# A change to a kernel

A Trainium2 kernel in raw Bass. Each change is traced through the code before it is run; then its result is given, and at the end why.

## The inputs

The reference program's inputs, by name, type and shape:

~~~text
L0_attn_x: float32 [4, 512, 512]
L0_attn_wq: float32 [512, 4096]
L0_attn_wk: float32 [512, 1024]
L0_attn_wv: float32 [512, 1024]
L0_attn_wo: float32 [4096, 512]
L0_ffn_weight: float32 [512, 512]
L0_ffn_scale_param: float32 [512]
L0_c: float32 [4, 512]
L0_wmod: float32 [512, 3072]
L1_attn_Wq: float32 [512, 512]
L1_attn_bq: float32 [512]
L1_attn_Wk: float32 [512, 512]
L1_attn_bk: float32 [512]
L1_attn_Wv: float32 [512, 512]
L1_attn_bv: float32 [512]
L1_attn_Wo: float32 [512, 512]
L1_attn_bo: float32 [512]
L1_ffn_route_w: float32 [8, 512]
L1_ffn_A: float32 [8, 16, 512]
L1_ffn_Bw: float32 [8, 512, 16]
L1_c: float32 [4, 512]
L1_wmod: float32 [512, 3072]
~~~

## The kernel

This version passes the check below. Parts that the changes do not touch are left out, as marked.

~~~python
from contextlib import ExitStack
import numpy as np
import concourse.bass as bass
from concourse import mybir
F32 = mybir.dt.float32
F32R = mybir.dt.float32r
BF16 = mybir.dt.bfloat16
I32 = mybir.dt.int32
ALU = mybir.AluOpType
ACT = mybir.ActivationFunctionType
AX = mybir.AxisListType
P = 128
B, T, D = 4, 512, 512
KT = D // P
HB = 2
NT = HB * T // P
TT = T // P
# ... lines 18 to 26 left out
LANES = 32
# ... lines 28 to 80 left out
class QkvWeights:
# ... lines 82 to 94 left out
    def his(self, act):
        act.wait_ge(self.b_came, 48)
        for i in QKV_ORDER:
            act.wait_ge(self.came[i], 16)
            for k in range(KT):
                self.nc.scalar.copy(self.wh[:, i, k], self.raw[:, i, k]).then_inc(self.hi, 1)
# ... lines 101 to 148 left out
class GroupWeights:
# ... lines 150 to 171 left out
    def split_hi(self, what, i):
        raw, hi, lo = self.parts(what, i)
        return self.nc.scalar.copy(hi, raw)
    def split_lo(self, what, i, engine=None):
# ... lines 176 to 178 left out
def stage_first(nc, held, a, half, weights):
    with Stage(nc, f"ln{half}") as st:
# ... lines 181 to 186 left out
        pT = [st.ps(f"pT{i}", [P, T]) for i in range(HB * KT)]
        stat_done, newton = st.sem("stat_done"), st.sem("newton")
        xn_done, turned, scaled = (st.sem(n) for n in ("xn_done", "turned", "scaled"))
# ... lines 190 to 195 left out
        if half == 0:
            cT, ec = st.sb("cT", [P, KT, 2 * B]), st.sb("ec", [P, KT, 2 * B])
            wm = [st.sb(f"wm{i}", [P, KT, D]) for i in range(2)]
            pM = pT[HB * KT - 2:]
            kept = [st.sb(f"kept{i}", [P, D]) for i in range(2)]
            summed = pT[HB * KT - 3][:, 0:2 * KT * B].rearrange("p (i m b) -> p i m b", i=2, b=B)
# ... lines 202 to 208 left out
        with nc.Block() as block:
# ... lines 210 to 291 left out
            def _(pe):
                def turn(b):
                    for j in range(TT):
                        pe.wait_ge(xn_done, b * TT + j + 1)
                        for k in range(KT):
                            mm = pe.transpose(pT[b * KT + k][:, j * P:(j + 1) * P], xn[:, b * TT + j, k * P:(k + 1) * P],
                                              held.ident)
                    mm.then_inc(turned, 1)
                if half == 0:
                    pe.wait_ge(ident_in, 16)
                    pe.wait_ge(silu_done, 1)
                    for i in range(2):
                        pe.wait_ge(wm_in[i], 16)
                        for k in range(KT):
                            mm = pe.matmul(pM[i][k * LANES:(k + 1) * LANES, :], held.silu[:, k, 0, :], wm[i][:, k, :], start=True, stop=True)
                        mm.then_inc(mod_full, 1)
                turn(0)
                if half == 0:
                    for i in range(2):
                        pe.wait_ge(mod_kept, i + 1)
                        for m in range(KT):
                            mm = pe.matmul(summed[:, i, m], kept[i][:, m * P:(m + 1) * P], held.pick, start=True, stop=True)
                        mm.then_inc(mod_summed, 1)
                    pe.wait_ge(mod_done, 2)
                turn(1)
            @block.scalar
            def _(act):
# ... lines 319 to 331 left out
                if half == 0:
                    for i in range(2):
                        act.wait_ge(mod_full, i + 1)
                        nc.scalar.copy(kept[i][:], pM[i][:]).then_inc(mod_kept, 1)
                for b in range(HB):
                    act.wait_ge(turned, b + 1)
                    if half == 0 and b == 0:
                        act.wait_ge(mod_done, 2)
                    for k in range(KT):
                        i = b * KT + k
                        nc.scalar.activation(hf[:, i, :], pT[i][:], ACT.Identity,
                                             bias=held.modh[:, 0, 0, k, b:b + 1],
                                             scale=held.modh[:, 0, 1, k, b:b + 1]).then_inc(scaled, 1)
                    for k in range(KT):
                        act.wait_ge(scaled, b * KT + k + 1)
                        nc.scalar.copy(hh[:, k, b * T:(b + 1) * T], hf[:, b * KT + k, :]).then_inc(act_hi, 1)
# ... lines 348 to 351 left out
NH = UNITS * R0
KEYS_AT = [None] + [R0 * (u - 1) + (u > 1) for u in range(1, UNITS)]
VALUES_AT = [None] + [R0 * (u - 1) + 2 for u in range(1, UNITS)]
STEP_KINDS = [[(kind, at.index(n)) for kind, at in (("K", KEYS_AT), ("V", VALUES_AT)) if n in at]
              + [("Q", n + 2)] * (n + 2 < NH) for n in range(NH)]
STEP_KINDS[0].reverse()
PROJ = [("K", 0), ("Q", 0), ("V", 0), ("Q", 1)] + [p for step in STEP_KINDS for p in step]
STEP_PROJ = [[PROJ.index(p) for p in step] for step in STEP_KINDS]
ROPE = [e for e, (kind, _) in enumerate(PROJ) if kind != "V"]
# ... lines 361 to 369 left out
def weight_splits():
# ... lines 371 to 373 left out
    for gr in range(GB - 1):
        n0 = 2 * R0 * gr
        used = lambda kind, i: PROJ.index((kind, i))
        at[n0 + 2].append(("kv", 0, gr + 1, used("K", 2 * gr + 1)))
# ... lines 378 to 380 left out
        for i in range(R0):
            at[n0 + 8 + i].append(("o", i, gr + 1, 4 * (4 * gr + 2 + i // 2) + 3))
    return at
SPLITS = weight_splits()
SPLIT_LIST = [s for step in SPLITS for s in step]
LATER = [(0, 2), (0, 5), (1, 2), (1, 5), (0, 3), (0, 4), (1, 0), (1, 1), (1, 3), (1, 4)]
NGATE = 4
LATER_AT = 55
STEP_OF = [0] * 4 + [n for n, step in enumerate(STEP_PROJ) for e in step]
def stage_groups(nc, held, a, wts, half):
    QS = HD ** -0.5
    with Stage(nc, f"gqa{half}") as st:
        hh, hl, x, y = held.hh, held.hl, held.x, held.y
        kh = [st.sb(f"kh{b}", [P, T], F32R) for b in range(2)]
        kl = [st.sb(f"kl{b}", [P, T], F32R) for b in range(2)]
        vt = held.gate[:, 0, :]
        vh = [st.sb(f"vh{b}", [P, T], F32R) for b in range(2)]
        vl = [st.sb(f"vl{b}", [P, T], F32R) for b in range(2)]
        qh = [st.sb(f"qh{i}", [P, T], F32R) for i in range(2)]
        ql = [st.sb(f"ql{i}", [P, T], F32R) for i in range(2)]
        rot = [x[:, TT + i, :] for i in range(2)]
        full = [x[:, TT + 2 + i, :] for i in range(2)]
        prob = [st.sb(f"prob{i}", [P, 10 * P]) for i in range(2)]
        pth, ptl = st.sb("pth", [P, 2, 10 * P], F32R), st.sb("ptl", [P, 2, 10 * P], F32R)
        oh = [st.sb(f"oh{i}", [P, 2, T], F32R) for i in range(2)]
        ol = [st.sb(f"ol{i}", [P, 2, T], F32R) for i in range(2)]
        nmax = [st.sb(f"nmax{i}", [P, TT]) for i in range(2)]
        den = [st.sb(f"den{i}", [P, TT]) for i in range(2)]
        rden = [st.sb(f"rden{i}", [P, TT]) for i in range(2)]
        pj = st.ps("pj", [P, T])
# ... lines 411 to 416 stand in the diff
        rotated, cosed = st.sem("rotated"), st.sem("cosed")
        v_out, v_turned, v_hi, v_lo = st.sem("v_out"), st.sem("v_turned"), st.sem("v_hi"), st.sem("v_lo")
        sined, roped, rope_hi, rope_lo = st.sem("sined"), st.sem("roped"), st.sem("rope_hi"), st.sem("rope_lo")
        s_full, max_done, exp_done = st.sem("s_full"), st.sem("max_done"), st.sem("exp_done")
        recip, normed = st.sem("recip"), st.sem("normed")
        pt_full, pt_hi, pt_lo = st.sem("pt_full"), st.sem("pt_hi"), st.sem("pt_lo")
        o_full, o_hi, o_lo = st.sem("o_full"), st.sem("o_hi"), st.sem("o_lo")
        w_full, w_added = st.sem("w_full"), st.sem("w_added")
        w_hi, w_lo = st.sem("w_hi"), st.sem("w_lo")
        x_back = st.sem("x_back")
        chunk_in, chunk_full, chunk_kept, chunk_summed, chunk_left = (st.sem(n) for n in (
            "chunk_in", "chunk_full", "chunk_kept", "chunk_summed", "chunk_left"))
        gate_step, gate_turned, gate_left = st.sem("gate_step"), st.sem("gate_turned"), st.sem("gate_left")
        sign_in, scale_step = st.sem("sign_in"), st.sem("scale_step")
        rows_out, gate_in = st.sem("rows_out"), st.sem("gate_in")
        later = LATER if half == 0 else []
        if later:
            gT = st.sb("gT", [P, NGATE, B, KT])
            NG = NGATE * B * KT
            gwork = st.sb("gwork", [P, 2 * NG])
            gabs, gsgn = gwork[:, 0:NG], gwork[:, NG:]
            kept = [wts.raw_kv[:, i].rearrange("p k n -> p (k n)") for i in range(2)]
            grow = gwork[0:NG, :]
            sp_scale, row_scale = st.sb("sp_scale", [P, KT]), st.sb("row_scale", [P, KT])
        bank = [pj] * len(PROJ)
        bank[1], bank[2], bank[4] = pO, pW, pW
        NTILES = NH // 2 * TT
        first_gated, first_new, first_stat, newton = (st.sem(n) for n in ("first_gated", "first_new", "first_stat", "newton"))
        stats = st.sb("stats", [P, TT, 6])
        var, half_var, step = (st.sb(n, [P, TT]) for n in ("var", "half_var", "step"))
        NEWTON = 3
        FIRST_ADDED = NTILES - 2 * TT
        def wbank(d):
            return pO if d % TT == 1 or d == NTILES - 1 else pW
        def split_no(what, i, group):
# ... lines 452 to 459 stand in the diff
            @block.sync
            def _(sp):
                wts.load_o(sp, wo_in, 0)
                if later:
                    sp.dma_start(sp_scale[:], a["scale_param"]).then_inc(sign_in, 16)
                for i in range(GB - 1):
                    if i:
                        sp.wait_ge(w_lo, last_split(("q", "kv"), i))
                    wts.load_qkv(sp, qkv_in, i + 1)
                    sp.wait_ge(w_lo, last_split(("o",), i))
                    wts.load_o(sp, wo_in, i + 1)
                sp.wait_ge(w_lo, last_split(("q", "kv"), GB - 1))
                if not later:
                    sp.wait_ge(v_turned, UNITS)
                    load_gates(sp, held, a, 0, half, gate_in)
                for j, (l, c) in enumerate(later):
                    if j == 6:
                        sp.wait_ge(w_lo, last_split(("o",), GB - 1))
                        sp.dma_start(wts.raw_o[:], a["w_sign"].rearrange("(k p) n -> p k n", p=P)).then_inc(sign_in, 16)
                    if j:
                        sp.wait_ge(chunk_full, j)
                    sp.dma_start(wts.raw_q[:], a["wmod0" if l == 0 else "wmod1"][:, c * D:(c + 1) * D].rearrange("(k p) n -> p k n", p=P)
                                 ).then_inc(chunk_in, 16)
                    if j == 7:
                        sp.wait_ge(rows_out, 16)
                        sp.wait_ge(v_turned, UNITS)
                        load_gates(sp, held, a, 0, half, gate_in)
                    if j == 6:
                        sp.wait_ge(gate_left, 1)
                        sp.dma_start(a["gates"].rearrange("g b (m p) -> (g b m) p", p=P), grow).then_inc(rows_out, 16)
# ... lines 490 to 496 left out
            def _(pe):
                def free(e):
                    kind, i = PROJ[e]
                    if kind == "V":
                        pe.wait_ge(v_out, i + 1)
                    else:
                        pe.wait_ge(cosed, ROPE.index(e) + 1)
                def project(e):
                    kind, i = PROJ[e]
# ... lines 506 to 516 left out
                    for k in range(KT):
# ... lines 518 to 523 left out
                        for wp, hp in ((wh, hh), (wh, hl), (wl, hh)):
                            mm = pe.matmul(bank[e][:], wp, hp[:, k, t], start=(n == 0), stop=(n == 3 * KT - 1))
                            n += 1
                    mm.then_inc(proj_full, 1)
                def turn_values(u):
                    pe.wait_ge(v_out, u + 1)
                    if u:
                        pe.wait_ge(pt_lo, 3 * (R0 * u - 2) + 2)
                    for j in range(TT):
                        mm = pe.transpose(pT[1][:, j * P:(j + 1) * P], vt[:, j * P:(j + 1) * P], held.ident)
                    mm.then_inc(v_turned, 1)
                def scores(n):
                    u, r = n // R0, n % 2
                    q, k = PROJ.index(("Q", n)), PROJ.index(("K", u))
                    def part(i, parts):
                        s, c = S_AT[i]
                        t, wide = slice(i * P, (i + 1) * P), max((i + 1) * P, NARROW)
                        for m in parts:
                            qp, kp = ((qh, kh), (qh, kl), (ql, kh))[m]
                            mm = pe.matmul(pS[s][:, c:c + wide], qp[r][:, t], kp[u % 2][:, 0:wide], start=(m == 0), stop=(m == 2))
                        return mm
                    def drained(s):
                        if n:
                            pe.wait_ge(max_done, 4 * (n - 1) + S_MAXES[s])
                    pe.wait_ge(rope_hi, ROPE.index(q) + 1)
                    pe.wait_ge(rope_lo, ROPE.index(k) + 1)
                    drained(0)
                    part(1, (0, 1))
                    drained(1)
                    part(0, (0, 1))
                    pe.wait_ge(rope_lo, ROPE.index(q) + 1)
                    part(1, (2,)).then_inc(s_full, 1)
                    part(0, (2,))
                    part(2, (0, 1, 2)).then_inc(s_full, 1)
                    drained(2)
                    if n >= 3:
                        pe.wait_ge(o_lo, (n - 1) // 2 * 2)
                    part(3, (0, 1, 2)).then_inc(s_full, 1)
                def turn(n, jobs):
# ... lines 563 to 570 stand in the diff
                            pe.wait_ge(v_lo, 1)
# ... lines 572 to 578 stand in the diff
                    u, m, last = 2 * p // R0, 0, 3 * len(blocks) - 1
                    for j, chunk, at, src, w in blocks:
                        pe.wait_ge(pt_lo, 3 * (2 * p + 1) + chunk + 1)
                        v = slice(j * P, (j + 1) * P)
                        for vp, pp in ((vh, pth), (vh, ptl), (vl, pth)):
                            mm = pe.matmul(out[:, :, at:at + w], vp[u % 2][:, v], pp[:, :, src:src + w], start=(m == 0), stop=(m == last))
                            m += 1
                    mm.then_inc(o_full, 1)
                def weigh_early(p):
                    if p == 0:
                        pe.wait_ge(cosed, 2)
                    else:
                        pe.wait_ge(w_added, TT * (p - 1) + 2)
                    pe.wait_ge(v_lo, 2 * p // R0 + 1)
                    weigh(p, early, [(0, 0, 0, PT_OFF[0], 2 * P), (1, 1, P, PT_OFF[1], P)])
                def weigh_late(p):
                    pe.wait_ge(max_done, 4 * min(2 * p + 3, NH))
                    weigh(p, late, [(0, 0, 0, PT_OFF[0] + 2 * P, 2 * P), (1, 1, 0, PT_OFF[1] + P, 2 * P),
                                    (2, 2, 0, PT_OFF[2], 2 * P), (3, 2, P, PT_OFF[3], P)])
                def out_proj(d):
                    pair, i = d // TT, d % TT
                    if d == 0:
                        free(4)
                    if i == 0:
                        pe.wait_ge(o_lo, 2 * pair + 2)
                        pe.wait_ge(w_lo, split_no("o", (2 * pair + 1) % R0, pair // (R0 * HB // 2)))
                    before = [f for f in range(max(0, d - TT), d) if wbank(f) is wbank(d)]
                    if before:
                        pe.wait_ge(w_added, before[-1] + 1)
                    t = slice(i * P, (i + 1) * P)
                    m = 0
                    for h in (2 * pair, 2 * pair + 1):
                        for op, wp in ((oh, wts.oh), (oh, wts.ol), (ol, wts.oh)):
                            mm = pe.matmul(wbank(d)[:], op[pair % 2][:, h % 2, t], wp[:, h % R0, :], start=(m == 0), stop=(m == 5))
                            m += 1
                    mm.then_inc(w_full, 1)
                def modulate(j):
                    n = LATER_AT + j
                    if j < len(later):
                        free(max(e for e in range(len(PROJ)) if bank[e] is pj and STEP_OF[e] <= n))
                        if j:
                            pe.wait_ge(chunk_kept, j)
                        pe.wait_ge(chunk_in, 16 * (j + 1))
                        for k in range(KT):
                            mm = pe.matmul(pj[k * LANES:(k + 1) * LANES, :], held.silu[:, k, later[j][0], :], wts.raw_q[:, k, :],
                                           start=True, stop=True)
                        mm.then_inc(chunk_full, 1)
                    if j:
                        pe.wait_ge(chunk_kept, j)
                        pe.wait_ge(pt_lo, 3 * min(n, NH - 1) + 3)
                        if j > 1:
                            pe.wait_ge(chunk_left, j - 1)
                        if j == NGATE + 1:
                            pe.wait_ge(gate_step, 5)
                            pe.transpose(pT[0][0:NGATE * B * KT, T - P:], gT[:].rearrange("p g b m -> p (g b m)"), held.ident).then_inc(gate_turned, 1)
                        for m in range(KT):
                            mm = pe.matmul(pT[0][:, m * B:(m + 1) * B], kept[(j - 1) % 2][:, m * P:(m + 1) * P], held.pick, start=True, stop=True)
                        mm.then_inc(chunk_summed, 1)
                for e in range(4):
                    project(e)
                turn_values(0)
                scores(0)
                for n in range(NH):
                    if n == 0:
# ... lines 643 to 659 stand in the diff
                    if n % 2 == 0:
                        if p:
                            out_proj(TT * (p - 1))
                            out_proj(TT * (p - 1) + 1)
                        if later and n >= LATER_AT:
                            modulate(n - LATER_AT)
                        if p:
                            out_proj(TT * (p - 1) + 2)
                    else:
                        weigh_early(p)
                        if p:
                            out_proj(TT * (p - 1) + 3)
                        weigh_late(p)
                        if later and n >= LATER_AT:
                            modulate(n - LATER_AT)
                for d in range(NTILES - TT, NTILES):
                    if later and d % 2:
                        modulate(len(later) - (NTILES - 1 - d) // 2)
                    out_proj(d)
            @block.scalar
            def _(act):
                def leave(e):
                    kind, i = PROJ[e]
                    act.wait_ge(proj_full, e + 1)
                    if kind == "V":
                        if i:
                            act.wait_ge(v_turned, i)
                        nc.scalar.copy(vt[:], bank[e][:]).then_inc(v_out, 1)
                        return
                    r = ROPE.index(e)
                    if r >= 2:
                        act.wait_ge(rope_lo, r - 1)
                    scale = QS if kind == "Q" else 1.0
                    nc.scalar.mul(rot[r % 2][0:64, :], bank[e][64:128, :], scale).then_inc(rotated, 1)
                    nc.scalar.mul(rot[r % 2][64:128, :], bank[e][0:64, :], scale).then_inc(rotated, 1)
                def value_his(u):
                    act.wait_ge(v_turned, u + 1)
                    if u >= 2:
                        act.wait_ge(o_full, R0 * (u - 1))
                    nc.scalar.copy(vh[u % 2][:], pT[1][:]).then_inc(v_hi, 1)
                def exps(n):
                    r = n % 2
                    for s, tiles in enumerate(S_OF):
                        act.wait_ge(max_done, 4 * n + S_MAXES[s])
                        if n >= 2 and s == 0:
                            act.wait_ge(recip, n - 1)
                        for i in tiles:
                            p = prob[r][:, P_OFF[i]:P_OFF[i] + (i + 1) * P]
                            ins = nc.scalar.activation(p, p, ACT.Exp, scale=-1.0,
                                                       bias=nmax[r][:, i:i + 1], accum_out=den[r][:, i:i + 1])
                        ins.then_inc(exp_done, 1)
                def pt_his(n, ks):
                    for k in ks:
                        act.wait_ge(pt_full, 3 * n + k + 1)
# ... lines 714 to 720 stand in the diff
                        act.wait_ge(w_full, TT * (p - 1))
                    nc.scalar.copy(oh[p % 2][:, :, part * HALF_T:(part + 1) * HALF_T], (early, late)[part]).then_inc(o_hi, 1)
                def keep(j):
                    act.wait_ge(chunk_full, j + 1)
                    if j >= 2:
                        act.wait_ge(chunk_summed, j - 1)
                    nc.scalar.copy(kept[j % 2], pj[:]).then_inc(chunk_kept, 1)
                def weight_his(n):
                    for what, i, group, user in SPLITS[n]:
                        if what != "o":
                            act.wait_ge(qkv_in, 32 * group)
                            act.wait_ge(proj_full, user + 1)
                        else:
                            act.wait_ge(wo_in, 16 * (group + 1))
                            if user is not None:
                                act.wait_ge(w_full, user + 1)
                        wts.split_hi(what, i).then_inc(w_hi, 1)
                for e in range(4):
                    leave(e)
                value_his(0)
                exps(0)
                for n in range(NH):
# ... lines 743 to 749 stand in the diff
                        exps(n + 1)
                    if n == NH - 2:
# ... lines 752 to 763 stand in the diff
                        if 0 <= n - LATER_AT < len(later):
                            keep(n - LATER_AT)
                        weight_his(n)
                    else:
                        output_hi(n // 2, 0)
                        weight_his(n)
                        output_hi(n // 2, 1)
                        if 0 <= n - LATER_AT < len(later):
                            keep(n - LATER_AT)
                for j in range(NH - LATER_AT, len(later)):
                    keep(j)
            @block.vector
            def _(dve):
                def leave(e):
                    kind, i = PROJ[e]
                    if kind == "V":
                        return
                    r = ROPE.index(e)
                    dve.wait_ge(rotated, 2 * r + 2)
                    scale = QS if kind == "Q" else 1.0
                    nc.vector.scalar_tensor_tensor(full[r % 2][:], bank[e][:], scale, held.cosT, ALU.mult,
                                                   ALU.mult).then_inc(cosed, 1)
                def value_los(u):
                    dve.wait_ge(v_hi, u + 1)
                    nc.vector.tensor_tensor(vl[u % 2][:], pT[1][:], vh[u % 2][:].bitcast(F32), ALU.subtract).then_inc(v_lo, 1)
                def rope_parts(e):
                    kind, i = PROJ[e]
                    if kind == "V":
                        return
                    r = ROPE.index(e)
                    dve.wait_ge(roped, r + 1)
                    if kind == "Q" and i >= 2:
                        dve.wait_ge(s_full, 3 * (i - 1))
                    if kind == "K" and i >= 2:
                        dve.wait_ge(s_full, 3 * R0 * (i - 1))
                    dst = kh[i % 2] if kind == "K" else qh[i % 2]
                    nc.vector.tensor_copy(dst[:], full[r % 2][:]).then_inc(rope_hi, 1)
                def maxes(n):
                    r = n % 2
                    if n >= 2:
                        dve.wait_ge(exp_done, 3 * (n - 1))
                        dve.wait_ge(pt_full, 3 * (n - 1))
                    for s, tiles in enumerate(S_OF):
                        dve.wait_ge(s_full, 3 * n + s + 1)
                        for i in tiles:
                            w, c = (i + 1) * P, S_AT[i][1]
                            nc.vector.tensor_tensor_reduce(prob[r][:, P_OFF[i]:P_OFF[i] + w], pS[s][:, c:c + w],
                                                           held.mask[:, T - w:T], -1.0, LARGEST, ALU.add, ALU.min,
                                                           nmax[r][:, i:i + 1]).then_inc(max_done, 1)
                def pt_los(n, ks):
# ... lines 814 to 820 stand in the diff
                    t = slice(part * HALF_T, (part + 1) * HALF_T)
                    nc.vector.tensor_tensor(ol[p % 2][:, :, t], (early, late)[part], oh[p % 2][:, :, t].bitcast(F32),
                                            ALU.subtract).then_inc(o_lo, 1)
                def norms(n):
                    dve.wait_ge(exp_done, 3 * n + 3)
                    nc.vector.reciprocal(rden[n % 2][:], den[n % 2][:]).then_inc(recip, 1)
                    dve.wait_ge(recip, n + 1)
                    for i in range(TT):
                        p = prob[n % 2][:, P_OFF[i]:P_OFF[i] + (i + 1) * P]
                        ins = nc.vector.tensor_scalar(p, p, rden[n % 2][:, i:i + 1], None, ALU.mult)
                    ins.then_inc(normed, 1)
                def add(d):
                    dve.wait_ge(w_full, d + 1)
                    if d >= TT:
                        dve.wait_ge(w_added, d - TT + 1)
                    j = (d // (2 * TT)) % HB * TT + d % TT
                    nc.vector.tensor_tensor(y[:, j, :], wbank(d)[:], y[:, j, :], ALU.add).then_inc(w_added, 1)
                links = [0]
                def link(ins):
                    links[0] += 1
                    ins.then_inc(newton, 1)
                    dve.wait_ge(newton, links[0])
                def first_residual(j):
                    dve.wait_ge(first_gated, j + 1)
                    nc.vector.tensor_tensor(held.x[:, j, :], held.x[:, j, :], y[:, j, :], ALU.add).then_inc(first_new, 1)
                    dve.wait_ge(first_new, j + 1)
                    nc.vector.bn_stats(stats[:, j, :], held.x[:, j, :]).then_inc(first_stat, 1)
                def first_norm():
                    for j in range(TT):
                        dve.wait_ge(first_stat, j + 1)
# ... lines 851 to 862 left out
                def modulation(j):
                    l, c = later[j]
                    dve.wait_ge(chunk_summed, j + 1)
                    got = pT[0][:, 0:KT * B].rearrange("p (m b) -> p m b", b=B)
                    if j == NGATE:
                        dve.wait_ge(gate_turned, 1)
                        nc.vector.tensor_copy(grow, pT[0][0:NGATE * B * KT, T - P:]).then_inc(gate_left, 1)
                    if j < NGATE:
                        nc.vector.tensor_copy(gT[:, j].rearrange("p b m -> p m b"), got).then_inc(chunk_left, 1)
                    else:
                        ci = (0, 1, 3, 4).index(c)
                        nc.vector.tensor_scalar(held.modT[:, l, ci], got, float(ci % 2), None, ALU.add).then_inc(chunk_left, 1)
                    if j == NGATE - 1:
                        g = gT[:].rearrange("p g b m -> p (g b m)")
                        dve.wait_ge(chunk_left, NGATE)
                        nc.vector.scalar_tensor_tensor(gabs, g, -1.0, g, ALU.mult, ALU.max).then_inc(gate_step, 1)
                        nc.vector.tensor_scalar(gsgn, g, 0.0, 2.0, ALU.is_ge, ALU.mult).then_inc(gate_step, 1)
                        dve.wait_ge(gate_step, 2)
                        nc.vector.tensor_scalar_max(gabs, gabs, 0.25).then_inc(gate_step, 1)
                        nc.vector.tensor_scalar_add(gsgn, gsgn, -1.0).then_inc(gate_step, 1)
                        dve.wait_ge(gate_step, 4)
                        nc.vector.tensor_tensor(g, gabs, gsgn, ALU.mult).then_inc(gate_step, 1)
                def sign_scale():
                    dve.wait_ge(sign_in, 32)
                    nc.vector.tensor_reduce(row_scale[:], wts.raw_o[:], AX.X, ALU.add, apply_absolute_value=True).then_inc(scale_step, 1)
                    dve.wait_ge(scale_step, 1)
                    nc.vector.tensor_scalar(row_scale[:], row_scale[:], 1.0 / D, 1e-8, ALU.mult, ALU.max).then_inc(scale_step, 1)
                    dve.wait_ge(scale_step, 2)
                    nc.vector.tensor_tensor(row_scale[:], row_scale[:], sp_scale[:], ALU.mult).then_inc(scale_step, 1)
                leave(0)
                leave(1)
                rope_parts(0)
                rope_parts(1)
                leave(3)
                value_los(0)
                rope_parts(3)
                maxes(0)
                norms(0)
                for n in range(NH):
# ... lines 902 to 908 stand in the diff
                        maxes(n + 1)
                    for e in step_e(n, 1):
                        rope_parts(e)
                    if n == 0:
                        rope_parts(STEP_PROJ[0][0])
                    if n + 1 < NH:
# ... lines 915 to 926 stand in the diff
                        value_los(n // R0 + 1)
                    p = n // 2
                    if n % 2:
                        output_lo(p, 0)
                    if p:
                        add(TT * (p - 1) + 3 * (n % 2))
                    for e in step_e(n, 0) if n else STEP_PROJ[0][1:]:
                        rope_parts(e)
                    if n % 2:
                        output_lo(p, 1)
                    elif p:
                        add(TT * (p - 1) + 1)
                    if later and n > LATER_AT:
                        modulation(n - LATER_AT - 1)
                        if n == NH - 2:
                            sign_scale()
                    if n % 2 == 0 and p:
                        add(TT * (p - 1) + 2)
                    if n == NH - 2:
                        first_residual(0)
                        first_residual(1)
                first_norm()
                for d in range(NTILES - TT, NTILES):
                    if later and d % 2:
                        modulation(len(later) - 1 - (NTILES - 1 - d) // 2)
                    add(d)
            @block.gpsimd
            def _(pool):
                def rope(e):
                    kind, i = PROJ[e]
# ... lines 957 to 962 left out
                    pool.wait_ge(cosed, r + 1)
                    nc.gpsimd.tensor_tensor(full[r % 2][:], full[r % 2][:], rot[r % 2][:], ALU.add).then_inc(roped, 1)
                def rope_lo_part(e):
                    kind, i = PROJ[e]
# ... lines 967 to 970 left out
                    hi, lo = (kh[i % 2], kl[i % 2]) if kind == "K" else (qh[i % 2], ql[i % 2])
# ... lines 972 to 988 left out
                pool.wait_ge(w_added, FIRST_ADDED)
# ... lines 990 to 992 left out
def stage_middle(nc, held, a, hf, signs, qkv, gates, later, kd0, half):
    with Stage(nc, f"mid{half}") as st:
# ... lines 995 to 1002 left out
        pT = [st.ps(f"pT{k}", [P, T]) for k in range(KT)]
# ... lines 1004 to 1006 left out
        xn_done, turned, scaled, h_hi, h_lo = (st.sem(n) for n in ("xn_done", "turned", "scaled", "h_hi", "h_lo"))
# ... lines 1008 to 1035 left out
        def item_bank(n):
            return pT[n % KT] if n < NI or n // KT == NI // KT + 1 else pF[n % KT]
        with nc.Block() as block:
# ... lines 1039 to 1065 left out
            def _(pool):
# ... lines 1067 to 1093 left out
                pool.wait_ge(turned, 2 * HB)
# ... lines 1095 to 1187 left out
            def _(pe):
                def turn(i):
                    b = batch(i)
                    into = pT
                    if i == LAST:
                        into = pF
                        pe.wait_ge(z_done, NT)
                    elif i:
                        pe.wait_ge(scaled, i * KT)
                    for j in range(TT):
                        if i == LAST:
                            pe.wait_ge(last_xn, j + 1)
                        else:
                            pe.wait_ge(xn_done, i * TT + j + 1)
                        for k in range(KT):
                            mm = pe.transpose(into[k][:, j * P:(j + 1) * P], y[:, b * TT + j, k * P:(k + 1) * P], held.ident)
                    mm.then_inc(turned, 1)
                def signed(j):
# ... lines 1206 to 1209 left out
                    for k in range(KT):
                        mm = pe.matmul(pF[j % 4][:], hf[j // TT][:, k, j % TT * P:(j % TT + 1) * P], sgn[:, k, :],
                                       start=(k == 0), stop=(k == KT - 1))
                    mm.then_inc(full, 1)
                def project(n):
# ... lines 1215 to 1219 left out
                    elif n >= NI + 4:
                        pe.wait_ge(left, n - 7)
                    c = slice(m * P, (m + 1) * P)
                    for k in range(KT):
# ... lines 1224 to 1227 left out
                        for i, (wp, hp) in enumerate(((wh, hh), (wh, hl), (wl, hh))):
                            mm = pe.matmul(item_bank(n)[:], wp[:, w, k, c], hp[:, k, b * T:(b + 1) * T],
                                           start=(k == 0 and i == 0), stop=(k == KT - 1 and i == 2))
                    mm.then_inc(p_full, 1)
                turn(0)
                signed(0)
                signed(1)
                turn(1)
                for j in range(2, NT):
                    signed(j)
                turn(2)
                for n in range(N):
                    if n == TURN:
                        turn(3)
                    project(n)
            @block.scalar
            def _(act):
                def features(i):
# ... lines 1246 to 1252 left out
                    act.wait_ge(turned, i + 1)
# ... lines 1254 to 1256 left out
                    for k in range(KT):
# ... lines 1258 to 1260 left out
                        nc.scalar.activation(hf[b if i < HB else 0][:, k], (pF if i == LAST else pT)[k][:], ACT.Identity, **by).then_inc(scaled, 1)
                        if i == HB:
                            nc.scalar.activation(hh[:, k, t], pT[k][:], ACT.Identity, **by).then_inc(h_hi, 1)
# ... lines 1264 to 1290 left out
VW = D1 + 1
UB = 4
LU = LO // UB
LC = 4
# ... lines 1295 to 1301 left out
def stage_heads_and_finish(nc, held, a, kd0, out, ws, gates, half):
    with Stage(nc, f"tail{half}") as st:
        NR, NS, NO, NK, NV = 4, 2, 3, 4, 3
# ... lines 1305 to 1325 left out
        pOf = [st.ps(f"pO{i}", [P, D]) for i in range(NO)]
        pO = [p[:, 0:LC * 4 * VW].rearrange("p (l r x) -> p l r x", l=LC, r=4) for p in pOf]
# ... lines 1328 to 1334 left out
        s_full, copied, top_done, shifted, exp_done, masked, turned = (st.sem(n) for n in (
            "s_full", "copied", "top_done", "shifted", "exp_done", "masked", "turned"))
# ... lines 1337 to 1356 left out
        def wait_bank(pe, kind, j):
            n = users.index((kind, j)) - 8
            if n < 0:
                if n >= NS - 8 + len(pG):
                    pe.wait_ge(o_left, CHUNKS)
                elif n >= len(pG) - 8:
# ... lines 1363 to 1396 left out
        with nc.Block() as block:
# ... lines 1398 to 1427 left out
            def _(pe):
                def scores(c):
# ... lines 1430 to 1434 left out
                    for l in range(LC):
                        for r in range(4):
                            mm = pe.matmul(pS[c % NS][32 * r:32 * r + 32, 4 * l:4 * l + 4, :],
                                           qq[u % NK // 2][rows(u), l0 + l, r * H1:(r + 1) * H1],
                                           kd[u % NK // 2][rows(u), :, 4 * (l0 + l) + r, :], start=True, stop=True)
                    mm.then_inc(s_full, 1)
                def weigh(c):
# ... lines 1442 to 1444 left out
                    pe.wait_ge(turned, c + 1)
                    if c >= NO:
                        pe.wait_ge(o_left, c - NO + 1)
                    for l in range(LC):
                        for j in range(4):
                            mm = pe.matmul(pO[c % NO][32 * j:32 * j + 32, l], pt[c % NR][:, 4 * l + j, :],
                                           bd[u % NV][:, :, :, s0 + 4 * l + j], start=True, stop=True)
                    mm.then_inc(pv_full, 1)
                def project(j):
                    pe.wait_ge(at_in[j // TT][j % TT], 64)
                    wait_bank(pe, "o", j)
                    for k in range(KT):
                        mm = pe.matmul(bank("o", j)[:], at[:, k, j * P:(j + 1) * P], out.w[:, k, :],
                                       start=(k == 0), stop=(k == KT - 1))
                    mm.then_inc(p_full, 1)
                def turn(j):
                    pe.wait_ge(xn_done, j + 1)
                    wait_bank(pe, "t", j)
                    for k in range(KT):
                        mm = pe.transpose(bank("t", j)[:, k * P:(k + 1) * P], xn[:, j % TT, k * P:(k + 1) * P], held.ident)
                    mm.then_inc(x_turned, 1)
                def down(j):
                    pe.wait_ge(scaled, KT * (j + 1))
                    wait_bank(pe, "a", j)
                    for k in range(KT):
                        mm = pe.matmul(bank("a", j)[:, 0:NA], hf[:, j % TT, k], ws.wA[:, k, :],
                                       start=(k == 0), stop=(k == KT - 1))
                    mm.then_inc(a_full, 1)
                def turn_weights(g):
                    pe.wait_ge(routed, g + 1)
                    wait_bank(pe, "w", g)
                    for j in groups[g]:
                        mm = pe.transpose(bank("w", g)[:, j % TT * P:(j % TT + 1) * P], wt[:, j % TT, :], held.ident)
                    mm.then_inc(w_turned, 1)
# ... lines 1479 to 1489 left out
                turn(0)
                turn(1)
                turn(2)
                down(0)
                turn(3)
# ... lines 1495 to 1498 left out
                turn(4)
                turn(5)
# ... lines 1501 to 1507 left out
                turn(6)
                turn(7)
# ... lines 1510 to 1517 left out
            def _(act):
# ... lines 1519 to 1529 left out
                def lowered(j):
# ... lines 1531 to 1533 left out
                    nc.scalar.copy(hs[:, j % TT, :], bank("a", j)[:, 0:NA]).then_inc(a_left, 1)
                def weights_left(g):
# ... lines 1536 to 1539 left out
                    nc.scalar.copy(wtT[:, c], bank("w", g)[:, c]).then_inc(w_left, 1)
                load_scores(act, 1)
                zeros = held.mask[:, 0:P].rearrange("p (o x) -> p o x", o=1).to_broadcast([P, 4 * LU, P])
                nc.scalar.copy(kd[1][:].rearrange("p j (s r) g -> p (j s) (r g)", r=4), zeros).then_inc(k_zeroed, 1)
                for c in range(CHUNKS + 1):
                    if c < CHUNKS:
# ... lines 1546 to 1548 left out
                        nc.scalar.copy(sc[c % NR][:], pS[c % NS][:]).then_inc(copied, 1)
# ... lines 1550 to 1574 left out
            def _(dve):
# ... lines 1576 to 1594 left out
                def transpose(c):
                    dve.wait_ge(masked, c + 1)
                    if c >= NR:
                        dve.wait_ge(pv_full, c - NR + 1)
                    nc.vector.transpose(pt[c % NR][:].rearrange("p t h -> p (t h)"),
                                        prob[c % NR][:].rearrange("p t h -> p (t h)")).then_inc(turned, 1)
                def output(c):
                    b, l0 = c // HALF, c % HALF * LC
                    dve.wait_ge(pv_full, c + 1)
                    nc.vector.reciprocal(rden[c % 2][:], pO[c % NO][:, :, :, D1:]).then_inc(recip, 1)
                    dve.wait_ge(recip, c + 1)
                    nc.vector.tensor_tensor(o[b][:, :, :, l0:l0 + LC].rearrange("p x j l -> p l j x"), pO[c % NO][:, :, :, 0:D1],
# ... lines 1607 to 1690 left out
            def _(pool):
# ... lines 1692 to 1697 left out
                for c in range(CHUNKS):
                    pool.wait_ge(top_done, c + 1)
                    if c >= NR:
                        pool.wait_ge(turned, c - NR + 1)
# ... lines 1702 to 1706 left out
def build(nc, a):
    with ExitStack() as ctx:
# ... lines 1709 to 1725 left out
        for half in range(B // HB):
# ... lines 1727 to 1734 left out
            with ExitStack() as octx:
# ... lines 1736 to 1738 left out
                with ExitStack() as qctx:
                    features(qctx, f"second{half}")
                    qkv = QkvWeights(qctx, nc, a, half)
                    with ExitStack() as sctx:
                        hf = [sctx.enter_context(nc.sbuf_tensor(f"mid{half}_hf{b}", [P, KT, T], F32)) for b in range(HB)]
# ... lines 1744 to 1778 left out
~~~

## The check

Each version is built for the chip and then run in the instruction-level simulator with its race detector on. The run must end, and the outputs must be finite and agree with the reference within bounds. A version can fail by a data race, a semaphore race, a deadlock, NaN or inf, wrong values, a read of memory that it has not written, or a refusal by the build. The simulator fills memory that was never written with NaN and refuses most reads of bytes that still belong to an earlier tile.

## Change 1, to the kernel above

~~~diff
--- before.py
+++ after.py
@@ -411,6 +411,7 @@
         pS = [st.ps(f"pS{i}", [P, T]) for i in range(3)]
         pT = [st.ps(f"pT{i}", [P, T]) for i in range(2)]
         pO, pW = st.ps("pO", [P, T]), st.ps("pW", [P, D])
+        turned = (pT[0], pT[1], pO)
         early, late = (p[:].rearrange("p (h t) -> p h t", h=2) for p in (pO, pS[2]))
         qkv_in, wo_in = st.sem("qkv_in"), st.sem("wo_in")
         proj_full = st.sem("proj_full")
@@ -452,8 +453,6 @@
             return next(n for n, s in enumerate(SPLIT_LIST) if s[:3] == (what, i, group)) + 1
         def last_split(kinds, group):
             return max(n for n, s in enumerate(SPLIT_LIST) if s[0] in kinds and s[2] == group) + 1
-        def key_step(n):
-            return any(PROJ[e][0] == "K" for e in step_e(n, 1))
         def step_e(n, slot):
             return [e for e in STEP_PROJ[n] if n and (PROJ[e][0] == "Q") == (slot == 0)]
         with nc.Block() as block:
@@ -563,8 +562,14 @@
                     for k, js in jobs:
                         if k == 0 and later and n > LATER_AT + 1:
                             pe.wait_ge(chunk_left, n - LATER_AT - 1)
-                        if 3 * n + k >= 2:
-                            pe.wait_ge(pt_lo, (3 * n, 3 * n - 1, 3 * n + 1)[k])
+                        if k < 2 and n:
+                            pe.wait_ge(pt_lo, 3 * n - 2 + k)
+                        elif k == 2 and n < 2:
+                            pe.wait_ge(cosed, 2)
+                        elif k == 2 and n % 2:
+                            pe.wait_ge(w_added, TT * (n // 2 - 1) + 2)
+                        elif k == 2:
+                            pe.wait_ge(o_lo, n - 1)
                         if k == 1 and n % R0 == R0 - 1 and n + 1 < NH:
                             pe.wait_ge(v_lo, n // R0 + 2)
                         if k == 1 and n == 0:
@@ -572,7 +577,7 @@
                         for j in js:
                             for i in range(j, TT):
                                 c = PT_OFF[j] - PT_CHUNK[k][0] + (i - j) * P
-                                mm = pe.transpose(pT[k % 2][:, c:c + P],
+                                mm = pe.transpose(turned[k][:, c:c + P],
                                                   prob[n % 2][:, P_OFF[i] + j * P:P_OFF[i] + (j + 1) * P], held.ident)
                         mm.then_inc(pt_full, 1)
                 def weigh(p, out, blocks):
@@ -643,17 +648,13 @@
                         for e in STEP_PROJ[0]:
                             project(e)
                     pe.wait_ge(normed, n + 1)
-                    turn(n, ((0, (0,)), (1, (1,))))
+                    turn(n, ((0, (0,)), (1, (1,)), (2, (2, 3))))
                     for e in step_e(n, 1):
                         project(e)
                     if n + 1 < NH:
                         scores(n + 1)
-                    if key_step(n):
-                        turn(n, ((2, (2, 3)),))
                     for e in step_e(n, 0):
                         project(e)
-                    if not key_step(n):
-                        turn(n, ((2, (2, 3)),))
                     if n % R0 == 2 and n // R0 + 1 < UNITS:
                         turn_values(n // R0 + 1)
                     p = n // 2
@@ -714,7 +715,7 @@
                         if n >= 2:
                             act.wait_ge(o_full, n // 2 * 2)
                         c, w = PT_CHUNK[k]
-                        nc.scalar.copy(pth[:, n % 2, c:c + w], pT[k % 2][:, 0:w]).then_inc(pt_hi, 1)
+                        nc.scalar.copy(pth[:, n % 2, c:c + w], turned[k][:, 0:w]).then_inc(pt_hi, 1)
                 def output_hi(p, part):
                     act.wait_ge(o_full, 2 * p + part + 1)
                     if p >= 2:
@@ -743,7 +744,7 @@
                     if n == 0:
                         for e in STEP_PROJ[0]:
                             leave(e)
-                    pt_his(n, (0, 1))
+                    pt_his(n, (0, 1, 2))
                     for e in step_e(n, 1):
                         leave(e)
                     if n + 1 < NH:
@@ -752,12 +753,8 @@
                         act.wait_ge(rope_lo, len(ROPE))
                         act.dma_start(x[:, TT:2 * TT, :], a["x"][(half * HB + 1) * T:(half * HB + 2) * T, :].rearrange("(j p) d -> p j d", p=P)
                                       ).then_inc(x_back, 16)
-                    if key_step(n):
-                        pt_his(n, (2,))
                     for e in step_e(n, 0):
                         leave(e)
-                    if not key_step(n):
-                        pt_his(n, (2,))
                     if n % R0 == 2 and n // R0 + 1 < UNITS:
                         value_his(n // R0 + 1)
                     if n % 2 == 0:
@@ -814,7 +811,7 @@
                     for k in ks:
                         dve.wait_ge(pt_hi, 3 * n + k + 1)
                         c, w = PT_CHUNK[k]
-                        nc.vector.tensor_tensor(ptl[:, n % 2, c:c + w], pT[k % 2][:, 0:w], pth[:, n % 2, c:c + w].bitcast(F32),
+                        nc.vector.tensor_tensor(ptl[:, n % 2, c:c + w], turned[k][:, 0:w], pth[:, n % 2, c:c + w].bitcast(F32),
                                                 ALU.subtract).then_inc(pt_lo, 1)
                 def output_lo(p, part):
                     dve.wait_ge(o_hi, 2 * p + part + 1)
@@ -902,7 +899,7 @@
                     if n == 0:
                         for e in STEP_PROJ[0]:
                             leave(e)
-                    pt_los(n, (0, 1))
+                    pt_los(n, (0, 1, 2))
                     for e in step_e(n, 1):
                         leave(e)
                     if n + 1 < NH:
@@ -915,12 +912,8 @@
                         norms(n + 1)
                     if n == NH - 1:
                         first_residual(2)
-                    if key_step(n):
-                        pt_los(n, (2,))
                     for e in step_e(n, 0):
                         leave(e)
-                    if not key_step(n):
-                        pt_los(n, (2,))
                     if n == NH - 1:
                         first_residual(3)
                     if n % R0 == 2 and n // R0 + 1 < UNITS:
~~~

### Trace

1. Hunks in order.
 - Tile list: adds `turned = (pT[0], pT[1], pO)`, so chunk 2 of the transposed probabilities moves from `pT[0]` to the bank `pO`.
 - `key_step` is removed.
 - PE `turn`: the waits per chunk are replaced, touching `pt_lo`, `cosed`, `w_added`, `o_lo`.
 - PE transposes write `turned[k]`.
 - PE main loop: all three chunks are turned at the head of step n, before the projections and `scores(n + 1)`.
 - ScalarE `pt_his` and VectorE `pt_los` read `turned[k]`, and both are called once with (0, 1, 2).

2. Users of `pO`. `bank[1]` is pO, used by projection 1, ("Q", 0). `early` is a view of pO, written by `weigh_early(p)` and read by `output_hi(p, 0)` and `output_lo(p, 0)`. `wbank(d)` gives pO for `d % TT == 1` and for the last d. Chunk 2 now joins them. All three waits chosen for k == 2 must cover the previous user.

3. PE order, from the loop. Step n: turn(n), step_e 1 projections, scores(n+1), step_e 0 projections, turn_values. Then even n: `out_proj(4(p-1))`, `out_proj(4(p-1)+1)`, modulate, `out_proj(4(p-1)+2)`. Odd n: `weigh_early(p)`, `out_proj(4(p-1)+3)`, `weigh_late(p)`, modulate.
 So pO is written in this order: proj 1; chunk 2 of n=0; chunk 2 of n=1; weigh_early(0); chunk 2 of n=2; out_proj(1) in step 2; chunk 2 of n=3; weigh_early(1); chunk 2 of n=4; out_proj(5), and so on.

4. Wait for n=0: `cosed` >= 2. ROPE lists entries 0, 1, 3, ...; projection 1 is r=1, and its last reader is the VectorE `scalar_tensor_tensor` that raises `cosed` to 2. ScalarE reads of pO come before, by `rotated`. Closed.
 For n=1: `cosed` 2 is long past, but the previous user is chunk 2 of n=0, read by `pt_los(0, 2)`, which makes `pt_lo` 3. Does anything on PE wait for that before chunk 2 of n=1? For n=1, k=0 waits `pt_lo` >= 3*1-2 = 1, and k=1 waits 2. Neither is 3. Other PE waits before it in steps 0 and 1 need a look.

5. PE waits between chunk 2 of n=0 and chunk 2 of n=1: step 0 projections of STEP_PROJ[0] come before `turn(0)`. `scores(1)` waits `max_done` >= 4*0+S_MAXES, `rope_hi`, and `rope_lo`. `pe.wait_ge(normed, 2)` at the head of step 1 waits on VectorE's `norms(1)`. VectorE order in step 0: `pt_los(0, (0, 1, 2))`, then `maxes(1)`, then `norms(1)`.
 `normed` >= 2 is incremented by a VectorE instruction issued after the `pt_los` ones. The queue is strict FIFO, and each DVE op's successor starts after the pipe drains. Within `norms(1)` there is also `dve.wait_ge(exp_done, 6)`; before it `exps(1)` on ScalarE needs `max_done`, which `maxes(1)` raises after `pt_los(0)`. Is that completion order enough?

6. Test the chain more explicitly. `pt_lo` 3 belongs to VectorE instruction I. Later on the same engine come `maxes(1)`'s reduces, then `reciprocal`, then the multiplies. Completion of a later DVE instruction implying completion of an earlier one is what the kernel already relies on: `ins.then_inc(normed, 1)` marks only the last multiply, `max_done` counts all, and `pt_lo` counts are awaited as prefixes. The Trainium skill's VectorE page describes the queue as in order, with the next op not starting until the pipe empties. A same-engine increment is therefore issue-ordered for a read that has been drained. In the old code, k=0 at n waited 3n, that is, all of step n-1.

7. Chunk 2, odd n >= 3: waits `w_added` >= 4*(n//2-1)+2. For n=3 that is 2: out_proj(1), d=1, was added. VectorE adds: step 2 has p=1: `add(0)`, `add(1)`, `add(2)`; so `w_added` 2 means d=1 left pO. Previous user by PE order is out_proj(1) in step 2. Exact. For n=5: 4*1+2 = 6, d=5. Good. Is `add(1)` reached before PE needs it? VectorE step 2 `add(1)` follows `rope_parts` and `pt_los(2, ...)`; PE is at step 3's head by then, all producers issued. No cycle.

8. Chunk 2, even n >= 2: waits `o_lo` >= n-1. `output_lo(p, 0)` makes `o_lo` 2p+1; for n=2, previous weigh_early is p=0, needing 1 = n-1. For n=4, p=1, 3 = n-1. Exact. VectorE runs `output_lo(p, 0)` in odd step n-1, before step n, and ScalarE `output_hi(p, 0)` in the same step. No cycle.

9. `weigh_early(p)` into pO after chunk 2 of n = 2p+1. It waits `cosed` 2 or `w_added`, then within `weigh` for chunk 0 it waits `pt_lo` >= 3*(2p+1)+1, and for chunk 1, +2. Its first matmuls overwrite pO columns with `start`. Chunk 2 of n=2p+1 is read by `pt_lo` 3*(2p+1)+3. So is the read of pO by `pt_his`/`pt_los` for chunk 2 ordered before weigh_early's first write? PE waits between: `scores(n + 1)` in step n: `max_done` >= 4n+S_MAXES, which are from `maxes(n)`, earlier than `pt_los(n)`. But `scores(n+1)` also waits `rope_hi`/`rope_lo` of Q n+1.

10. Follow p=0, n=1. `scores(2)` needs `rope_lo` of ("Q", 2), at `STEP_PROJ[0]`. STEP_KINDS[n] holds ("Q", n+2), so Q 2 is projected in step 0 and its rope parts run in VectorE step 0; nothing waits on `pt_los(1)`. After `scores(2)` come `step_e(1, 0)` projections (Q 3): the `project` waits are left out (lines 506 to 516), probably a bank wait `free` of the previous pj user. The previous pj user leaves in step 1 or before. If step 1 has a K or V (slot 1), `leave(e)` of that entry follows `pt_los(1, (0, 1, 2))` on VectorE, and freeing it orders them; otherwise the previous pj user left in step 0.

11. K and V positions: KEYS_AT = R0*(u-1)+(u>1), VALUES_AT = R0*(u-1)+2. R0 is not printed; from `4 * (4 * gr + 2 + i // 2) + 3` and `NH // 2`, R0 is 4. K at steps 0, 5, 9, ...; V at 2, 6, 10. Odd steps 1, 3, 7, 11 carry only Q. In those, Q n+2 needs the pj of Q n+1, which left in step n-1. So no projection wait reaches `pt_los(n)` there.

12. `turn_values` runs only at `n % 4 == 2`. So at n=1 and n=3, between chunk 2's transposes and `weigh_early`, the remaining waits are `weigh_early`'s own: p=0 `cosed` 2 and `v_lo` 1, p=1 `w_added` 2 and `v_lo` 1, then `pt_lo` 3n+1 before the first matmul. `pt_lo` counts chunk 0 at 3n+1, chunk 1 at 3n+2, chunk 2 at 3n+3. In the old code chunk 2 was in pT[0], so `pt_lo` 3n+2 sufficed there.

13. Could `pt_lo` 3n+1 imply the chunk 2 read? VectorE runs chunk 0, chunk 1, chunk 2 subtractions in that order, each waiting on `pt_hi`; 3n+1 fires two instructions before chunk 2's. ScalarE's copy of pO likewise carries `pt_hi` 3n+3. Nothing orders either with weigh_early's first matmul into `out[:, :, 0:256]` of pO. Does `scores(n+1)` carry it by another route? Its `o_lo` wait for n+1 >= 3 is on earlier pairs: at n=3, scores(4) waits (4-1)//2*2 = 2, `output_lo(0, 1)`, in step 1. Not it.
 Projection Q of step 3 and `drained(2)`, `max_done` of n: earlier than `pt_los(n)` too.

14. A real overlap: chunk 2 is 3 blocks, `PT_OFF[2]` plus `PT_OFF[3]`, columns 0 to 383 of pO; weigh_early writes columns from 0 in each 256-wide half. Same bank, same quadrants, same bytes. The Trainium skill's PSUM page says the matmul write against an engine read of one bank and quadrant is not arbitrated and raises a collision. In time, `scores(n+1)` and a projection run meanwhile, but time is no order for the race detector.

15. Other places, briefly. Chunk 0's wait 3n-2 covers chunk 0 of n-1 in pT[0]; the `modulate` sums in pT[0] are covered by the `chunk_left` line and by `pt_lo` 3*min(n, NH-1)+3. Chunk 1's 3n-1 covers chunk 1; pT[1]'s values are covered by `v_lo`. `turn_values(u)` waits 3*(4u-2)+2, chunk 1 of its step. out_proj(4(p-1)+1) in even step n overwrites pO after chunk 2 of n: `before` for d=1 is empty, or d-4; its `o_lo` wait is on the pair before, so at n=2 out_proj(1) also lacks a wait for `pt_lo` 9. `turn_values(1)` there waits `v_out` 2, raised by ScalarE's V `leave`, which follows `pt_his(2)`; only ScalarE's read is covered, not VectorE's unless a Q projection's `free` intervenes.

16. Forecast. No cycle was found, and the operands are legal: the transposes fit a bank and both readers may read PSUM. The fault met first is `weigh_early(0)` at n=1, writing pO while nothing orders the chunk 2 reads by ScalarE and VectorE before it; it is missing on every schedule. The unseen waits in `project` could alter this only if they reach past step n's `pt_los`, which steps 1 and 3 give no reason for. A data race on pO is expected.

Verdict before the run: it fails with a data race (chance of passing: 12 in 100).

### Result

The version failed with a data race.

~~~text
PsumBankConflict: PSUM bank conflict (core 0): PE WRITE(gqa0_pO) and the earlier Activation READ(gqa0_pO) both use PSUM bank 6, partitions 0-31, and nothing orders them: the earlier instruction is Activation instruction #56 and engine PE is only synchronized with Activation instructions through #54.
Prior Instruction I-5979 : ACT TensorCopy wait:S[gqa0_pt_full]>=6 out=[dt.float32r@gqa0_pth_set+2176:[[2560, 128], [1, 384]]] in=[dt.float32@gqa0_pO_set:[[512, 128], [1, 384]]]  update:S[gqa0_pt_hi]++1
Current Instruction I-578 :  PE Matmult wait:S[gqa0_pt_lo]>=4 out=[dt.float32@gqa0_pO_set:[[512, 128], [1, 512]]] in=[dt.float32r@gqa0_pth_set:[[2560, 128], [1280, 2], [1, 256]], dt.float32r@gqa0_vh0_set:[[512, 128], [1, 128]]] start_tensor_calc=True stop_tensor_calc=False tile_size=(128, 128) tile_position=(0, 0) 
~~~

## Trying a fix

Steps 12 to 14 found this: PE's `pt_lo` >= 4 is `weigh_early(0)`; Activation's `pt_full` >= 6 is chunk 2 of n=1, in `gqa0_pO`. `weigh_early` needs `pt_lo` 6 * p + 6. Step 15's `out_proj(1)` slip recurs every pair and needs chunk 2 drained too.

~~~diff
--- before.py
+++ after.py
@@ -591,4 +591,5 @@
                     mm.then_inc(o_full, 1)
                 def weigh_early(p):
+                    pe.wait_ge(pt_lo, 6 * p + 6)
                     if p == 0:
                         pe.wait_ge(cosed, 2)
@@ -611,4 +612,6 @@
                     if before:
                         pe.wait_ge(w_added, before[-1] + 1)
+                    if i == 1:
+                        pe.wait_ge(pt_lo, 3 * min(2 * pair + 3, NH))
                     t = slice(i * P, (i + 1) * P)
                     m = 0
~~~

Each VectorE subtraction follows ScalarE's copy through `pt_hi`, so the third `pt_lo` count of a step closes both reads of `pO`. Both engines drain chunk 2 at the head of the step, before anything that needs the blocked matmuls, so no cycle appears. In the tail `min` caps the count at 3 * NH. Chunk 2 of n=1 follows chunk 2 of n=0 through `normed` 2. Left-out lines remain the main risk; passing is likely. Chance of passing: 88 in 100.

The patched version passed the check.

The run passed, so waiting for chunk 2 cures the fault; the patched version was not run on a chip. It gives up starting `weigh_early`'s first products before chunk 2 has left pO. The `out_proj` hunk was not run alone. "every pair" is too wide: for the last pair no chunk 2 comes between, so `min(2 * pair + 3, NH)` repeats a count already met.

## Why change 1 failed

A later TensorE write in a PSUM bank and quadrant has to be ordered after another engine's last read of the earlier data there, here by the count that this read raises or by one that is raised only after it; an earlier chunk's count of the same step does not cover it.

In the kernel before the change chunk 2 lay in `pT[k % 2]`, that is pT[0]. Its next writer there was chunk 0 of the next step, which waited for all three counts through the 3n of `(3 * n, 3 * n - 1, 3 * n + 1)[k]`, or in the late steps `modulate`, which waits for the same count by `3 * min(n, NH - 1) + 3`.

The rule is in the message, and the Trainium skill's PSUM page agrees: a TensorE write at the same time as a ScalarE read of one bank and quadrant is a collision, and the reader mostly gets wrong data. A run on the chip could end with that error or with wrong values.

The trace in hindsight. The forecast was right; steps 12 and 13 decided it.

Step 6 says "the next op not starting until the pipe empties", and step 5 says the like. That page also says that an op that is not held starts earlier and that the drain is no visibility fence. The patched version leaves that `normed` route as it was; the simulator passed it, and no run shows the chip.

Step 11 says "needs the pj of Q n+1". At n=1 that is wrong: Q 2 is entry 4, `bank[4]` is pW, and the latest pj user is K 1, entry 5. It still leaves in step 0. Step 10's "a K or V" is too wide: VectorE's `leave` returns at once for a V, so freeing a V covers only ScalarE's read. Step 1 has neither, so the forecast stands.

The second fault, in step 15, `out_proj(1)` before `pt_lo` 9, was never shown by a run; the patched version waits for 9. The `o_lo` wait that step 15 gives to `out_proj(4(p-1)+1)` stands under `if i == 0`, so it is that of the `out_proj` before it; the finding stands. Steps 10, 11 and 15 guessed at left-out `project` waits.

To carry over. When a change moves a tile into a PSUM bank with other users, list every later writer of that bank and check that some wait orders it after the moved tile's last read; an earlier chunk's count does not.
